# A change to a kernel

A Trainium2 kernel in raw Bass. Each change is traced through the code before it is run; then its result is given, and at the end why.

## The inputs

The reference program's inputs, by name, type and shape:

~~~text
r_dense_features: float32 [512, 128]
ids: int32 [512, 26]
tbl_0: float32 [12500, 128]
tbl_1: float32 [1000, 128]
tbl_2: float32 [1250, 128]
tbl_3: float32 [12500, 128]
tbl_4: float32 [125000, 128]
tbl_5: float32 [1250, 128]
tbl_6: float32 [12500, 128]
tbl_7: float32 [1250, 128]
tbl_8: float32 [1000, 128]
tbl_9: float32 [1250, 128]
tbl_10: float32 [1000, 128]
tbl_11: float32 [1250, 128]
tbl_12: float32 [12500, 128]
tbl_13: float32 [1000, 128]
tbl_14: float32 [12500, 128]
tbl_15: float32 [12500, 128]
tbl_16: float32 [1000, 128]
tbl_17: float32 [1250, 128]
tbl_18: float32 [1000, 128]
tbl_19: float32 [1250, 128]
tbl_20: float32 [12500, 128]
tbl_21: float32 [12500, 128]
tbl_22: float32 [1000, 128]
tbl_23: float32 [1250, 128]
tbl_24: float32 [1250, 128]
tbl_25: float32 [1250, 128]
W_top1: float32 [607, 512]
b_top1: float32 [512]
W_top2: float32 [512, 256]
b_top2: float32 [256]
W_top3: float32 [256, 1]
~~~

## The kernel

This version passes the check below.

~~~python
from contextlib import ExitStack, nullcontext
import concourse.bass as bass
from concourse import mybir
ALU = mybir.AluOpType
ACT = mybir.ActivationFunctionType
F32 = mybir.dt.float32
U32 = mybir.dt.uint32
F32R = mybir.dt.float32r
P = 128
QUAD = 32
def dlrm_tower_kernel(nc, dense, ids, tables, W1, b1, W2, b2, W3, out):
    B, D = dense.shape
    F = ids.shape[1]
    NV = F + 1
    NT = B // P
    N1 = W1.shape[1]
    N2 = W2.shape[1]
    N1T, N2T = N1 // P, N2 // P
    TH = NV // 3
    ZC = -(-2 * TH // 4)
    QUADS = [(g0, rows, first + g0, rest + g0)
             for rows, first, rest in ((2 * TH, 0, 2 * TH), (TH, 2 * TH, TH)) for g0 in (0, TH - ZC)]
    GS = 4
    CH = 32
    NCH = P // CH
    BG = CH // GS // 2
    NPK = 6
    small = min(tb.shape[0] for tb in tables)
    picks = [v for v in range(1, NV) if tables[v - 1].shape[0] == small][-NPK:]
    R = 8
    R_ACT = 1
    R_DVE = R - R_ACT
    LO_AT = 2
    KP = small // R
    assert KP * R == small and small <= 2048 and KP <= P and B <= 512 and len(picks) == NPK
    TPG = 4
    gathered_vs = [v for v in range(NV) if v not in picks]
    GROUPS = [gathered_vs[n:n + TPG] for n in range(0, len(gathered_vs), TPG)]
    NG = len(GROUPS)
    GPE = NG // 2
    assert D == P and B % (2 * P) == 0 and N1T == 4 and N2T == 2 and NG % 2 == 0
    assert NV == 3 * TH and TH <= 2 * ZC and BG * GS * NV <= 512
    def runs(vs):
        out, n = [], 0
        while n < len(vs):
            m = n + 1
            while m < len(vs) and vs[m] == vs[m - 1] + 1:
                m += 1
            out.append((n, vs[n], m - n))
            n = m
        return out
    dense_t = dense.rearrange("(p t) d -> p t d", t=NT)
    ids_t = ids.bitcast(U32).rearrange("(p t) f -> p t f", t=NT)
    with ExitStack() as ctx:
        def sb(name, shape, dt=F32):
            return ctx.enter_context(nc.sbuf_tensor(name, shape, dt))
        def psum(name, shape):
            return ctx.enter_context(nc.psum_tensor(name, shape, F32))
        def sem(name):
            return ctx.enter_context(nc.semaphore(name))
        def two(name):
            return [sem(name + "0"), sem(name + "1")]
        ident = sb("ident", [P, P])
        idx = sb("idx", [P, 2, F], U32)
        vecs = sb("vecs", [P, 2, NV, D])
        vecsT = sb("vecsT", [P, 2, P, QUAD])
        denseT = sb("denseT", [P, 2, P])
        Z = sb("Z", [P, ZC, P])
        Wz = sb("Wz", [P, ZC, N1])
        Wda = sb("Wda", [P, N1])
        Wdb = sb("Wdb", [P, N1])
        Wd = sb("Wd", [P, N1])
        W2s = sb("W2s", [P, N1T, N2])
        NR = N1T + 2 * N2T
        rows = sb("rows", [NR, P])
        cols = sb("cols", [P, NR])
        h1 = sb("h1", [P, N1T, P])
        h2 = sb("h2", [P, N2T, P])
        y = sb("y", [1, P, NT])
        zeros = sb("zeros", [P, N1])
        ids_all = sb("ids_all", [P, NT, F], U32)
        idsf = sb("idsf", [P, NT, F], F32R)
        ident_r = sb("ident_r", [P, P], F32R)
        row_no = sb("row_no", [P, R])
        row_neg = sb("row_neg", [P, R])
        wanted = sb("wanted", [KP, NPK, B])
        apart = sb("apart", [KP, R_ACT, B])
        table = sb("table", [KP, NPK, R, D])
        onehot = sb("onehot", [KP, 2, R, B], F32R)
        tab_hi = sb("tab_hi", [KP, NPK, R, D], F32R)
        tab_lo = sb("tab_lo", [KP, 2, R, D], F32R)
        picked = sb("picked", [P, NPK, B])
        tpb = psum("tpb", [P, 2, TPG * P])
        gram = psum("gram", [P, 2, 2, 512])
        mlp = psum("mlp", [P, 2, 512])
        l2_acc = [mlp[:, 0, 0:P], gram[:, 0, 0, 0:P]]
        l3_acc = mlp[0:1, 1, 0:P]
        idx_loaded = two("idx_loaded")
        dense_loaded = two("dense_loaded")
        gathered = [[sem(f"gathered{s}_{g}") for g in range(NG)] for s in range(2)]
        ids_all_loaded = sem("ids_all_loaded")
        idsf_ready = sem("idsf_ready")
        row_no_ready = sem("row_no_ready")
        table_loaded = [sem(f"table_loaded{u}") for u in range(NPK)]
        hi_ready = sem("hi_ready")
        lo_ready = sem("lo_ready")
        ids_spread = sem("ids_spread")
        wanted_ready = sem("wanted_ready")
        apart_ready = sem("apart_ready")
        onehot_dve = sem("onehot_dve")
        onehot_act = sem("onehot_act")
        selected = sem("selected")
        picked_ready = sem("picked_ready")
        ident_zero = sem("ident_zero")
        ident_ready = sem("ident_ready")
        zeros_ready = sem("zeros_ready")
        wz_zeroed = sem("wz_zeroed")
        pad_zeroed = sem("pad_zeroed")
        wz_loaded = sem("wz_loaded")
        wd_loaded = sem("wd_loaded")
        wd_ready = sem("wd_ready")
        w2_loaded = sem("w2_loaded")
        rows_loaded = sem("rows_loaded")
        cols_full = sem("cols_full")
        cols_ready = sem("cols_ready")
        tile_transposed = sem("tile_transposed")
        tp_full = two("tp_full")
        tp_copied = two("tp_copied")
        gram_full = sem("gram_full")
        rest_filled = two("rest_filled")
        gram_copied = two("gram_copied")
        l1_full = two("l1_full")
        h1_ready = two("h1_ready")
        l2_full = two("l2_full")
        h2_ready = two("h2_ready")
        l3_full = sem("l3_full")
        y_copied = sem("y_copied")
        y_stored = sem("y_stored")
        block = ctx.enter_context(nc.Block())
        SETUP_GROUPS = [[], [0], [1], [2], [3], [4, 5]] + [[]] * (NPK - 5)
        def wz_parts():
            def place(slot):
                k = 2 * (slot // TH) + (slot % TH >= ZC)
                return QUAD * k, slot % TH - QUADS[k][0]
            parts, row = [], D
            for x in range(NV - 1):
                n = NV - 1 - x
                if x < TH:
                    n0 = 2 * TH - x - 1
                    p0, g = place(x)
                    parts.append((Wz[p0 + x + 1:p0 + 2 * TH, g, :], W1[row:row + n0, :]))
                    for a, m in ((0, ZC), (ZC, TH - ZC)):
                        p0, g = place(TH + a)
                        parts.append((Wz[p0 + x:p0 + x + 1, g:g + m, :],
                                      W1[row + n0 + a:row + n0 + a + m, :].rearrange("(o g) n -> o g n", o=1)))
                else:
                    p0, g = place(x if x < 2 * TH else x - 2 * TH)
                    parts.append((Wz[p0 + x + 1:p0 + NV, g, :], W1[row:row + n, :]))
                row += n
            return parts
        def if_next(eng, i, s):
            return eng.If(i < NT // 2 - 1) if s else nullcontext()
        def after(i, s):
            return (i + 1, 0) if s else (i, 1)
        @block.sync
        def _(sp):
            def load_tile(t, s):
                sp.dma_start(idx[:, s, :], ids_t[:, t, :]).then_inc(idx_loaded[s], 16)
                sp.dma_start(vecs[:, s, 0, :], dense_t[:, t, :]).then_inc(dense_loaded[s], 16)
            def load_table(u):
                sp.dma_start(table[:, u], tables[picks[u] - 1].rearrange("(p r) d -> p r d", r=R)
                             ).then_inc(table_loaded[u], 16)
            sp.dma_start(ids_all[:], ids_t).then_inc(ids_all_loaded, 16)
            sp.dma_start(idx[:, 0, :], ids_t[:, 0, :]).then_inc(idx_loaded[0], 16)
            load_table(0)
            load_table(1)
            sp.dma_start(vecs[:, 0, 0, :], dense_t[:, 0, :]).then_inc(dense_loaded[0], 16)
            sp.dma_start(rows[0:N1T, :], b1.rearrange("(n p) -> n p", p=P)).then_inc(rows_loaded, 16)
            sp.dma_start(rows[N1T:N1T + N2T, :], b2.rearrange("(n p) -> n p", p=P)).then_inc(rows_loaded, 16)
            sp.dma_start(rows[N1T + N2T:NR, :], W3.rearrange("(n p) o -> n (p o)", p=P)).then_inc(rows_loaded, 16)
            for u in range(2, NPK):
                load_table(u)
            load_tile(1, 1)
            sp.dma_start(Wda[:], W1[0:D, :]).then_inc(wd_loaded, 16)
            sp.dma_start(Wdb[:], W1[W1.shape[0] - D:W1.shape[0], :]).then_inc(wd_loaded, 16)
            sp.wait_ge(wz_zeroed, 1)
            for dst, src in wz_parts():
                sp.dma_start(dst, src).then_inc(wz_loaded, 16)
            sp.dma_start(W2s[:], W2.rearrange("(k p) n -> p k n", p=P)).then_inc(w2_loaded, 16)
            with sp.Fori(1, NT // 2) as i:
                for s in range(2):
                    sp.wait_ge(tile_transposed, 2 * i + s - 1)
                    load_tile(2 * i + s, s)
            sp.wait_ge(y_copied, NT)
            sp.dma_start(out.rearrange("b o -> o b"), y[:].rearrange("o p t -> o (p t)")).then_inc(y_stored, 16)
            sp.wait_ge(y_stored, 16)
        @block.gpsimd
        def _(pool):
            nc.gpsimd.memset(ident[:], 0.0).then_inc(ident_zero, 1)
            nc.gpsimd.iota(row_no[:], [[1, R]], base=0, channel_multiplier=R,
                           allow_small_or_imprecise_dtypes=True).then_inc(row_no_ready, 1)
            nc.gpsimd.iota(row_neg[:], [[-1, R]], base=0, channel_multiplier=-R,
                           allow_small_or_imprecise_dtypes=True).then_inc(row_no_ready, 1)
            pool.wait_ge(ident_zero, 1)
            nc.gpsimd.affine_select(out=ident[:], in_=ident[:], compare_op=ALU.not_equal, fill=1.0, base=0,
                                    pattern=[[-1, P]], channel_multiplier=1).then_inc(ident_ready, 1)
            def gather(s):
                for g, vs in enumerate(GROUPS):
                    for v in vs:
                        if v:
                            nc.gpsimd.indirect_dma_start(
                                vecs[:, s, v, :], None, tables[v - 1],
                                bass.IndirectOffsetOnAxis(idx[:, s, v - 1:v], 0)).then_inc(gathered[s][g], 16)
            for s in range(2):
                pool.wait_ge(idx_loaded[s], 16)
                gather(s)
            with pool.Fori(1, NT // 2) as i:
                for s in range(2):
                    pool.wait_ge(tile_transposed, 2 * i + s - 1)
                    pool.wait_ge(idx_loaded[s], 16 * (i + 1))
                    gather(s)
        def copy_out(e, eng, copy, relu):
            def transposes(i, s, groups):
                for g in groups:
                    if g % 2 != e:
                        continue
                    eng.wait_ge(tp_full[e], GPE * (2 * i + s) + g // 2 + 1)
                    if g == 0:
                        copy(denseT[:, s, :], tpb[:, e, 0:P])
                    for n, v0, nv in runs(GROUPS[g]):
                        last = copy(vecsT[:, s, :, v0:v0 + nv],
                                    tpb[:, e, n * P:(n + nv) * P].rearrange("d (v b) -> d b v", v=nv))
                    last.then_inc(tp_copied[e], 1)
            def products(i, s):
                for ch in range(NCH):
                    eng.wait_ge(gram_full, NCH * (2 * i + s) + ch + 1)
                    def fill(j, k, n, c0):
                        src = gram[QUAD * j:QUAD * j + n, ch % 2, :, 0:BG * GS * NV].rearrange(
                            "r a (q j c) -> r j a q c", q=BG, j=GS)[:, j, :, :, c0:c0 + ZC]
                        dst = Z[QUAD * k:QUAD * k + n, :, CH * ch:CH * (ch + 1)].rearrange(
                            "r c (a q j) -> r j a q c", q=BG, j=GS)[:, j]
                        return copy(dst, src)
                    for j in (2 * e, 2 * e + 1):
                        for k, (g0, rows_first, first, rest) in enumerate(QUADS):
                            last = fill(j, k, QUAD, rest)
                        last.then_inc(rest_filled[e], 1)
                    for j in (0, 1):
                        eng.wait_ge(rest_filled[e], 2 * (NCH * (2 * i + s) + ch) + j + 1)
                        for k, (g0, rows_first, first, rest) in enumerate(QUADS):
                            last = fill(2 * e + j, k, rows_first, first)
                    last.then_inc(gram_copied[e], 1)
            def layer1(i, s):
                eng.wait_ge(l1_full[e], 2 * i + s + 1)
                for n in (2 * e, 2 * e + 1):
                    last = relu(h1[:, n, :], mlp[:, e, (n % 2) * P:(n % 2 + 1) * P], cols[:, n:n + 1])
                last.then_inc(h1_ready[e], 1)
            def layer2(i, s):
                eng.wait_ge(l2_full[e], 2 * i + s + 1)
                relu(h2[:, e, :], l2_acc[e], cols[:, N1T + e:N1T + e + 1]).then_inc(h2_ready[e], 1)
            return transposes, products, layer1, layer2
        @block.vector
        def _(dve):
            def relu(dst, src, bias):
                return nc.vector.tensor_scalar(dst, src, bias, 0.0, ALU.add, ALU.max)
            transposes, products, layer1, layer2 = copy_out(0, dve, nc.vector.tensor_copy, relu)
            nc.vector.memset(zeros[:], 0.0).then_inc(zeros_ready, 1)
            dve.wait_ge(zeros_ready, 1)
            for g in range(ZC):
                if g == ZC // 2:
                    dve.wait_ge(ids_all_loaded, 16)
                    nc.vector.tensor_copy(idsf[:], ids_all[:]).then_inc(idsf_ready, 1)
                    dve.wait_ge(ident_ready, 1)
                    nc.vector.tensor_copy(ident_r[:], ident[:]).then_inc(idsf_ready, 1)
                last = nc.vector.tensor_copy(Wz[:, g, :], zeros[:])
            last.then_inc(wz_zeroed, 1)
            dve.wait_ge(row_no_ready, 2)
            for u in range(NPK):
                dve.wait_ge(wanted_ready, u + 1)
                if u >= 2:
                    dve.wait_ge(selected, u - 1)
                for r in range(R_DVE):
                    nc.vector.tensor_scalar(onehot[:, u % 2, r, :], wanted[:, u, :], row_no[0:KP, r:r + 1],
                                            None, ALU.is_equal).then_inc(onehot_dve, 1)
                    if r == LO_AT:
                        dve.wait_ge(hi_ready, u + 1)
                        nc.vector.tensor_tensor(tab_lo[:, u % 2], table[:, u], tab_hi[:, u].bitcast(F32),
                                                ALU.subtract).then_inc(lo_ready, 1)
                if u == 0:
                    dve.wait_ge(cols_full, 1)
                    nc.vector.tensor_copy(cols[:], tpb[:, 0, 0:NR]).then_inc(cols_ready, 1)
                if u >= 2:
                    transposes(0, 0, SETUP_GROUPS[u - 1])
            transposes(0, 0, SETUP_GROUPS[NPK - 1])
            dve.wait_ge(wd_loaded, 32)
            nc.vector.tensor_tensor(Wd[:], Wda[:], Wdb[:], ALU.add).then_inc(wd_ready, 1)
            dve.wait_ge(cols_ready, 1)
            transposes(0, 0, SETUP_GROUPS[NPK])
            with dve.Fori(0, NT // 2) as i:
                for s in range(2):
                    products(i, s)
                    with if_next(dve, i, s):
                        transposes(*after(i, s), [0])
                    layer1(i, s)
                    layer2(i, s)
                    with if_next(dve, i, s):
                        transposes(*after(i, s), [2])
                    dve.wait_ge(l3_full, 2 * i + s + 1)
                    nc.vector.tensor_copy(y[:, :, bass.ds(2 * i + s, 1)].rearrange("o p t -> o (p t)"),
                                          l3_acc).then_inc(y_copied, 1)
                    with if_next(dve, i, s):
                        transposes(*after(i, s), range(3, NG))
        @block.scalar
        def _(act):
            def relu(dst, src, bias):
                return nc.scalar.activation(dst, src, ACT.Relu, bias=bias)
            transposes, products, layer1, layer2 = copy_out(1, act, nc.scalar.copy, relu)
            def place_picked(i, s):
                first = (2 * i + s) * P if isinstance(i, int) else nc.s_assert_within((2 * i + s) * P, 0, B - P)
                for u, v in enumerate(picks):
                    nc.scalar.copy(vecsT[:, s, :, v], picked[:, u, bass.ds(first, P)])
            act.wait_ge(zeros_ready, 1)
            for s in range(2):
                last = nc.scalar.copy(vecsT[:, s, 0:P // 2, NV:QUAD],
                                      zeros[:, 0:P // 2 * (QUAD - NV)].rearrange("p (b v) -> p b v", v=QUAD - NV))
                last = nc.scalar.copy(vecsT[:, s, P // 2:P, NV:QUAD],
                                      zeros[:, 0:P // 2 * (QUAD - NV)].rearrange("p (b v) -> p b v", v=QUAD - NV))
            last.then_inc(pad_zeroed, 1)
            act.wait_ge(row_no_ready, 2)
            def spread(u):
                act.wait_ge(ids_spread, u + 1)
                nc.scalar.copy(wanted[:, u, :], gram[0:KP, u // 2 % 2, u % 2, :]).then_inc(wanted_ready, 1)
            def high_part(u):
                act.wait_ge(table_loaded[u], 16)
                nc.scalar.copy(tab_hi[:, u], table[:, u]).then_inc(hi_ready, 1)
            def one_hot(u):
                if u >= 2:
                    act.wait_ge(selected, u - 1)
                if u >= 1:
                    act.wait_ge(onehot_act, R_ACT * u)
                act.wait_ge(wanted_ready, u + 1)
                for r in range(R_ACT):
                    nc.scalar.activation(apart[:, r, :], wanted[:, u, :], ACT.Abs,
                                         bias=row_neg[0:KP, R_DVE + r:R_DVE + r + 1]).then_inc(apart_ready, 1)
                for r in range(R_ACT):
                    act.wait_ge(apart_ready, R_ACT * u + r + 1)
                    nc.scalar.activation(onehot[:, u % 2, R_DVE + r, :], apart[:, r, :], ACT.Relu,
                                         bias=1.0, scale=-1.0).then_inc(onehot_act, 1)
            def keep_picked(u):
                act.wait_ge(selected, u + 1)
                nc.scalar.copy(picked[:, u, :], mlp[:, u % 2, :]).then_inc(picked_ready, 1)
            spread(0)
            high_part(0)
            spread(1)
            for u in range(NPK):
                one_hot(u)
                if u + 1 < NPK:
                    high_part(u + 1)
                if u + 2 < NPK:
                    spread(u + 2)
                if u >= 1:
                    keep_picked(u - 1)
            transposes(0, 0, [1])
            keep_picked(NPK - 1)
            transposes(0, 0, [3])
            act.wait_ge(cols_ready, 1)
            act.wait_ge(picked_ready, NPK)
            place_picked(0, 0)
            transposes(0, 0, [5])
            with act.Fori(0, NT // 2) as i:
                for s in range(2):
                    products(i, s)
                    with if_next(act, i, s):
                        transposes(*after(i, s), [1])
                        place_picked(*after(i, s))
                    layer1(i, s)
                    layer2(i, s)
                    with if_next(act, i, s):
                        transposes(*after(i, s), range(3, NG))
        @block.tensor
        def _(pe):
            def transposes(i, s, groups):
                t = 2 * i + s
                for g in groups:
                    e = g % 2
                    if isinstance(i, int) and GPE * t + g // 2 == 0:
                        pass
                    else:
                        pe.wait_ge(tp_copied[e], GPE * t + g // 2)
                    if g == 0:
                        pe.wait_ge(dense_loaded[s], 16 * (i + 1))
                    pe.wait_ge(gathered[s][g], 16 * (len(GROUPS[g]) - (g == 0)) * (i + 1))
                    for n, v in enumerate(GROUPS[g]):
                        last = nc.tensor.transpose(tpb[:, e, n * P:(n + 1) * P], vecs[:, s, v, :], ident[:])
                    last.then_inc(tp_full[e], 1)
            def dense_layer1(s):
                for n in range(N1T):
                    nc.tensor.matmul(mlp[:, n // 2, (n % 2) * P:(n % 2 + 1) * P], Wd[:, n * P:(n + 1) * P],
                                     denseT[:, s, :], start=(n % 2 == 0), stop=False, skip_group_check=True)
            def products(i, s):
                t = 2 * i + s
                for e in range(2):
                    pe.wait_ge(tp_copied[e], GPE * (t + 1))
                for ch in range(NCH):
                    if ch >= 2:
                        for e in range(2):
                            pe.wait_ge(gram_copied[e], NCH * t + ch - 1)
                    for m in range(CH // GS):
                        b = CH * ch + GS * m
                        o = (m % BG) * GS * NV
                        last = nc.tensor.matmul(
                            gram[:, ch % 2, m // BG, o:o + GS * NV],
                            vecsT[:, s, b:b + GS, :].rearrange("d b v -> d (b v)"),
                            vecsT[:, s, b:b + GS, 0:NV], start=True, stop=True)
                        if ch == 0 and m == 0:
                            last.then_inc(tile_transposed, 1)
                    last.then_inc(gram_full, 1)
            def layers12(i, s):
                t = 2 * i + s
                for e in range(2):
                    pe.wait_ge(gram_copied[e], NCH * (t + 1))
                pe.wait_ge(wz_loaded, 16 * len(wz_parts()))
                for n in range(N1T):
                    for g in range(ZC):
                        last = nc.tensor.matmul(mlp[:, n // 2, (n % 2) * P:(n % 2 + 1) * P],
                                                Wz[:, g, n * P:(n + 1) * P], Z[:, g, :], start=False,
                                                stop=(g == ZC - 1), skip_group_check=True)
                    if n % 2:
                        last.then_inc(l1_full[n // 2], 1)
                pe.wait_ge(w2_loaded, 16)
                for half in range(2):
                    pe.wait_ge(h1_ready[half], t + 1)
                    for e in range(N2T):
                        for n in (2 * half, 2 * half + 1):
                            last = nc.tensor.matmul(l2_acc[e], W2s[:, n, e * P:(e + 1) * P], h1[:, n, :],
                                                    start=(n == 0), stop=(n == N1T - 1))
                        if half:
                            last.then_inc(l2_full[e], 1)
            def layer3(i, s):
                for e in range(N2T):
                    pe.wait_ge(h2_ready[e], 2 * i + s + 1)
                    last = nc.tensor.matmul(l3_acc, cols[:, N1T + N2T + e:N1T + N2T + e + 1],
                                            h2[:, e, :], start=(e == 0), stop=(e == N2T - 1))
                last.then_inc(l3_full, 1)
            pe.wait_ge(ident_ready, 1)
            pe.wait_ge(idsf_ready, 2)
            def spread(u):
                if u >= 4:
                    pe.wait_ge(wanted_ready, u - 3)
                for t in range(NT):
                    last = nc.tensor.matmul(gram[:, u // 2 % 2, u % 2, t * P:(t + 1) * P],
                                            idsf[:, t, picks[u] - 1:picks[u]].to_broadcast([P, P]), ident_r[:],
                                            start=True, stop=True)
                last.then_inc(ids_spread, 1)
            for u in range(3):
                spread(u)
            pe.wait_ge(rows_loaded, 48)
            nc.tensor.transpose(tpb[:, 0, 0:NR], rows[:], ident[0:NR, 0:NR]).then_inc(cols_full, 1)
            for u in range(NPK):
                if 1 <= u < NPK - 2:
                    spread(u + 2)
                if u >= 2:
                    pe.wait_ge(picked_ready, u - 1)
                pe.wait_ge(hi_ready, u + 1)
                for r in range(R):
                    if r < R_DVE:
                        pe.wait_ge(onehot_dve, R_DVE * u + r + 1)
                    else:
                        pe.wait_ge(onehot_act, R_ACT * u + r - R_DVE + 1)
                    nc.tensor.matmul(mlp[:, u % 2, :], tab_hi[:, u, r, :], onehot[:, u % 2, r, :],
                                     start=(r == 0), stop=False)
                    if r == LO_AT:
                        pe.wait_ge(lo_ready, u + 1)
                    for q in range(LO_AT + 1) if r == LO_AT else [r] if r > LO_AT else []:
                        last = nc.tensor.matmul(mlp[:, u % 2, :], tab_lo[:, u % 2, q, :], onehot[:, u % 2, q, :],
                                                start=False, stop=(q == R - 1))
                last.then_inc(selected, 1)
                if u == 0:
                    pe.wait_ge(cols_ready, 1)
                transposes(0, 0, SETUP_GROUPS[u])
            transposes(0, 0, SETUP_GROUPS[NPK])
            pe.wait_ge(picked_ready, NPK)
            pe.wait_ge(wd_ready, 1)
            dense_layer1(0)
            pe.wait_ge(pad_zeroed, 1)
            pe.wait_ge(wanted_ready, NPK)
            with pe.Fori(0, NT // 2) as i:
                for s in range(2):
                    products(i, s)
                    with if_next(pe, i, s):
                        transposes(*after(i, s), [0, 1])
                    layers12(i, s)
                    with if_next(pe, i, s):
                        transposes(*after(i, s), [2])
                    layer3(i, s)
                    with if_next(pe, i, s):
                        transposes(*after(i, s), range(3, NG))
                        pe.wait_ge(y_copied, 2 * i + s + 1)
                        dense_layer1(1 - s)
_TABLES = [f'tbl_{f}' for f in range(26)]
_INS = ['r_dense_features', 'ids'] + _TABLES + ['W_top1', 'b_top1', 'W_top2', 'b_top2', 'W_top3']
def kernel(**inputs):
    import numpy as np
    import concourse.bacc as bacc
    from concourse.bass_utils import run_bass_kernel_spmd
    nc = bacc.Bacc("TRN2", target_bir_lowering=False, num_devices=1)
    arrays, aps = {}, {}
    for name in _INS:
        a = np.ascontiguousarray(inputs[name])
        arrays[f"in_{name}_dram"] = a
        aps[name] = nc.dram_tensor(f"in_{name}_dram", a.shape, mybir.dt.from_np(a.dtype), kind="ExternalInput").ap()
    out = nc.dram_tensor("out_0_dram", (aps['ids'].shape[0], 1), F32, kind="ExternalOutput").ap()
    dlrm_tower_kernel(nc, aps['r_dense_features'], aps['ids'], [aps[t] for t in _TABLES], aps['W_top1'],
                      aps['b_top1'], aps['W_top2'], aps['b_top2'], aps['W_top3'], out)
    r = run_bass_kernel_spmd(nc, [arrays], core_ids=[0])
    return r.results[0]["out_0_dram"]
~~~

## The check

Each version is built for the chip and then run in the instruction-level simulator with its race detector on. The run must end, and the outputs must be finite and agree with the reference within bounds. A version can fail by a data race, a semaphore race, a deadlock, NaN or inf, wrong values, a read of memory that it has not written, or a refusal by the build. The simulator fills memory that was never written with NaN and refuses most reads of bytes that still belong to an earlier tile.

## Change 1, to the kernel above

~~~diff
--- before.py
+++ after.py
@@ -93,6 +93,7 @@
         tpb = psum("tpb", [P, 2, TPG * P])
         gram = psum("gram", [P, 2, 2, 512])
         mlp = psum("mlp", [P, 2, 512])
+        spread_ids = ([gram[:, n // 2, n % 2, :] for n in range(4)] + [tpb[:, n, :] for n in range(2)])[:NPK]
         l2_acc = [mlp[:, 0, 0:P], gram[:, 0, 0, 0:P]]
         l3_acc = mlp[0:1, 1, 0:P]
         idx_loaded = two("idx_loaded")
@@ -137,7 +138,8 @@
         y_copied = sem("y_copied")
         y_stored = sem("y_stored")
         block = ctx.enter_context(nc.Block())
-        SETUP_GROUPS = [[], [0], [1], [2], [3], [4, 5]] + [[]] * (NPK - 5)
+        SETUP_GROUPS = [[], [0], [1], [2], [3], [4, 5]]
+        assert len(SETUP_GROUPS) == NPK and NPK <= 6
         def wz_parts():
             def place(slot):
                 k = 2 * (slot // TH) + (slot % TH >= ZC)
@@ -219,6 +221,8 @@
                     pool.wait_ge(tile_transposed, 2 * i + s - 1)
                     pool.wait_ge(idx_loaded[s], 16 * (i + 1))
                     gather(s)
+        blocks = [(j, k) for j in range(GS) for k in range(4)]
+        SHARES = [[blocks[0:4], blocks[4:7]], [blocks[7:12], blocks[12:16]]]
         def copy_out(e, eng, copy, relu):
             def transposes(i, s, groups):
                 for g in groups:
@@ -240,14 +244,14 @@
                         dst = Z[QUAD * k:QUAD * k + n, :, CH * ch:CH * (ch + 1)].rearrange(
                             "r c (a q j) -> r j a q c", q=BG, j=GS)[:, j]
                         return copy(dst, src)
-                    for j in (2 * e, 2 * e + 1):
-                        for k, (g0, rows_first, first, rest) in enumerate(QUADS):
-                            last = fill(j, k, QUAD, rest)
+                    for share in SHARES[e]:
+                        for j, k in share:
+                            last = fill(j, k, QUAD, QUADS[k][3])
                         last.then_inc(rest_filled[e], 1)
-                    for j in (0, 1):
-                        eng.wait_ge(rest_filled[e], 2 * (NCH * (2 * i + s) + ch) + j + 1)
-                        for k, (g0, rows_first, first, rest) in enumerate(QUADS):
-                            last = fill(2 * e + j, k, rows_first, first)
+                    for n, share in enumerate(SHARES[e]):
+                        eng.wait_ge(rest_filled[e], 2 * (NCH * (2 * i + s) + ch) + n + 1)
+                        for j, k in share:
+                            last = fill(j, k, QUADS[k][1], QUADS[k][2])
                     last.then_inc(gram_copied[e], 1)
             def layer1(i, s):
                 eng.wait_ge(l1_full[e], 2 * i + s + 1)
@@ -287,14 +291,12 @@
                                                 ALU.subtract).then_inc(lo_ready, 1)
                 if u == 0:
                     dve.wait_ge(cols_full, 1)
-                    nc.vector.tensor_copy(cols[:], tpb[:, 0, 0:NR]).then_inc(cols_ready, 1)
-                if u >= 2:
+                    nc.vector.tensor_copy(cols[:], mlp[:, 1, 0:NR]).then_inc(cols_ready, 1)
+                if u >= 1:
                     transposes(0, 0, SETUP_GROUPS[u - 1])
-            transposes(0, 0, SETUP_GROUPS[NPK - 1])
             dve.wait_ge(wd_loaded, 32)
             nc.vector.tensor_tensor(Wd[:], Wda[:], Wdb[:], ALU.add).then_inc(wd_ready, 1)
-            dve.wait_ge(cols_ready, 1)
-            transposes(0, 0, SETUP_GROUPS[NPK])
+            transposes(0, 0, SETUP_GROUPS[NPK - 1])
             with dve.Fori(0, NT // 2) as i:
                 for s in range(2):
                     products(i, s)
@@ -314,10 +316,9 @@
             def relu(dst, src, bias):
                 return nc.scalar.activation(dst, src, ACT.Relu, bias=bias)
             transposes, products, layer1, layer2 = copy_out(1, act, nc.scalar.copy, relu)
-            def place_picked(i, s):
+            def place_picked(i, s, u):
                 first = (2 * i + s) * P if isinstance(i, int) else nc.s_assert_within((2 * i + s) * P, 0, B - P)
-                for u, v in enumerate(picks):
-                    nc.scalar.copy(vecsT[:, s, :, v], picked[:, u, bass.ds(first, P)])
+                nc.scalar.copy(vecsT[:, s, :, picks[u]], picked[:, u, bass.ds(first, P)])
             act.wait_ge(zeros_ready, 1)
             for s in range(2):
                 last = nc.scalar.copy(vecsT[:, s, 0:P // 2, NV:QUAD],
@@ -328,7 +329,7 @@
             act.wait_ge(row_no_ready, 2)
             def spread(u):
                 act.wait_ge(ids_spread, u + 1)
-                nc.scalar.copy(wanted[:, u, :], gram[0:KP, u // 2 % 2, u % 2, :]).then_inc(wanted_ready, 1)
+                nc.scalar.copy(wanted[:, u, :], spread_ids[u][0:KP]).then_inc(wanted_ready, 1)
             def high_part(u):
                 act.wait_ge(table_loaded[u], 16)
                 nc.scalar.copy(tab_hi[:, u], table[:, u]).then_inc(hi_ready, 1)
@@ -350,28 +351,30 @@
                 nc.scalar.copy(picked[:, u, :], mlp[:, u % 2, :]).then_inc(picked_ready, 1)
             spread(0)
             high_part(0)
-            spread(1)
+            for u in range(1, NPK):
+                spread(u)
             for u in range(NPK):
                 one_hot(u)
                 if u + 1 < NPK:
                     high_part(u + 1)
-                if u + 2 < NPK:
-                    spread(u + 2)
                 if u >= 1:
                     keep_picked(u - 1)
-            transposes(0, 0, [1])
+                    if u == 1:
+                        act.wait_ge(cols_ready, 1)
+                    act.wait_ge(picked_ready, u)
+                    place_picked(0, 0, u - 1)
+                    transposes(0, 0, SETUP_GROUPS[u - 1])
             keep_picked(NPK - 1)
-            transposes(0, 0, [3])
-            act.wait_ge(cols_ready, 1)
             act.wait_ge(picked_ready, NPK)
-            place_picked(0, 0)
-            transposes(0, 0, [5])
+            place_picked(0, 0, NPK - 1)
+            transposes(0, 0, SETUP_GROUPS[NPK - 1])
             with act.Fori(0, NT // 2) as i:
                 for s in range(2):
                     products(i, s)
                     with if_next(act, i, s):
                         transposes(*after(i, s), [1])
-                        place_picked(*after(i, s))
+                        for u in range(NPK):
+                            place_picked(*after(i, s), u)
                     layer1(i, s)
                     layer2(i, s)
                     with if_next(act, i, s):
@@ -392,8 +395,8 @@
                     for n, v in enumerate(GROUPS[g]):
                         last = nc.tensor.transpose(tpb[:, e, n * P:(n + 1) * P], vecs[:, s, v, :], ident[:])
                     last.then_inc(tp_full[e], 1)
-            def dense_layer1(s):
-                for n in range(N1T):
+            def dense_layer1(s, e):
+                for n in (2 * e, 2 * e + 1):
                     nc.tensor.matmul(mlp[:, n // 2, (n % 2) * P:(n % 2 + 1) * P], Wd[:, n * P:(n + 1) * P],
                                      denseT[:, s, :], start=(n % 2 == 0), stop=False, skip_group_check=True)
             def products(i, s):
@@ -443,21 +446,15 @@
                 last.then_inc(l3_full, 1)
             pe.wait_ge(ident_ready, 1)
             pe.wait_ge(idsf_ready, 2)
-            def spread(u):
-                if u >= 4:
-                    pe.wait_ge(wanted_ready, u - 3)
+            for u in range(NPK):
                 for t in range(NT):
-                    last = nc.tensor.matmul(gram[:, u // 2 % 2, u % 2, t * P:(t + 1) * P],
+                    last = nc.tensor.matmul(spread_ids[u][:, t * P:(t + 1) * P],
                                             idsf[:, t, picks[u] - 1:picks[u]].to_broadcast([P, P]), ident_r[:],
                                             start=True, stop=True)
                 last.then_inc(ids_spread, 1)
-            for u in range(3):
-                spread(u)
             pe.wait_ge(rows_loaded, 48)
-            nc.tensor.transpose(tpb[:, 0, 0:NR], rows[:], ident[0:NR, 0:NR]).then_inc(cols_full, 1)
+            nc.tensor.transpose(mlp[:, 1, 0:NR], rows[:], ident[0:NR, 0:NR]).then_inc(cols_full, 1)
             for u in range(NPK):
-                if 1 <= u < NPK - 2:
-                    spread(u + 2)
                 if u >= 2:
                     pe.wait_ge(picked_ready, u - 1)
                 pe.wait_ge(hi_ready, u + 1)
@@ -476,18 +473,18 @@
                 last.then_inc(selected, 1)
                 if u == 0:
                     pe.wait_ge(cols_ready, 1)
+                    pe.wait_ge(wanted_ready, NPK)
                 transposes(0, 0, SETUP_GROUPS[u])
-            transposes(0, 0, SETUP_GROUPS[NPK])
+            pe.wait_ge(wd_ready, 1)
             pe.wait_ge(picked_ready, NPK)
-            pe.wait_ge(wd_ready, 1)
-            dense_layer1(0)
+            dense_layer1(0, 0)
             pe.wait_ge(pad_zeroed, 1)
-            pe.wait_ge(wanted_ready, NPK)
             with pe.Fori(0, NT // 2) as i:
                 for s in range(2):
                     products(i, s)
                     with if_next(pe, i, s):
                         transposes(*after(i, s), [0, 1])
+                    dense_layer1(s, 1)
                     layers12(i, s)
                     with if_next(pe, i, s):
                         transposes(*after(i, s), [2])
@@ -495,7 +492,7 @@
                     with if_next(pe, i, s):
                         transposes(*after(i, s), range(3, NG))
                         pe.wait_ge(y_copied, 2 * i + s + 1)
-                        dense_layer1(1 - s)
+                        dense_layer1(1 - s, 0)
 _TABLES = [f'tbl_{f}' for f in range(26)]
 _INS = ['r_dense_features', 'ids'] + _TABLES + ['W_top1', 'b_top1', 'W_top2', 'b_top2', 'W_top3']
 def kernel(**inputs):
~~~

### Trace

1. Hunks in order.
 - `spread_ids`: six [P,512] views, four gram banks and two tpb banks.
 - `SETUP_GROUPS`: six entries plus an assert.
 - `SHARES`: splits the 16 (j,k) Z fills 7 to DVE and 9 to ACT; touches gram, Z, `rest_filled`.
 - DVE: cols read from `mlp[:, 1, 0:NR]`; setup transposes from u>=1; the wait on `cols_ready` goes.
 - ACT: `place_picked` takes u; all spreads move ahead of the one-hots; setup transposes move inside the u loop.
 - PE: `dense_layer1(s, e)` does one mlp bank; six spreads up front without waits; `wanted_ready` waited at u == 0; dense bank 1 moves into each tile.

2. Shapes. The 27 vectors minus 6 picks leave 21 gathered, so there are 6 groups (the last holds one), NG=6 and GPE=3. `wanted` is [KP,6,B], and the old copy took a 512-wide bank into it, so B=512 and NT=4. Each `spread_ids[u]` is 512 fp32 = 2 KiB, one bank. PE writes four 128-column pieces, and ACT reads `spread_ids[u][0:KP]` as [KP,512]. ACT may read PSUM. No new allocation is made.

3. Could a spread overwrite something unread? Banks: u=0..3 the four gram banks, u=4 tpb 0, u=5 tpb 1. Each is its first use, so no wait is due. ACT reads after `act.wait_ge(ids_spread, u + 1)`. The next tpb write is group 0, at PE u=1, after `pe.wait_ge(wanted_ready, NPK)` at u == 0, and `SETUP_GROUPS[0]` is empty. The next gram write is `products`, later still. PE writes and ACT reads meanwhile lie in different banks. Closed.

4. cols in mlp bank 1. PE transposes rows there and increments `cols_full`; u=0 products go to mlp bank 0. DVE copies and increments `cols_ready`. PE waits `cols_ready` after u=0, before u=1 writes bank 1. Is the DVE read of its own cols as a relu scalar still ordered, with its wait deleted? The Trainium skill warns, on VectorE, that a same-engine read-after-write needs a semaphore. One exists indirectly: PE waits `cols_ready`, then completes u=1 and raises `selected` to 2; DVE at u=3 waits `selected` >= 2, long before `layer1`. ACT waits `cols_ready` itself at u=1. Closed.

5. Setup progress by hand. PE issues groups after u: 1:[0], 2:[1], 3:[2], 4:[3], 5:[4,5].
 - DVE takes group 0 at u=2 and 2 at u=4, then 4 after the loop; each time its one-hots for that u come first.
 - ACT takes group 1 at u=3 (after `keep_picked(2)`, `selected` >= 3), group 3 at u=5, and 5 at the end.
 - PE group 2 after u=3 needs `tp_copied[0]` >= 1, from DVE u=2. Group 3 after u=4 needs `tp_copied[1]` >= 1, from ACT u=3. Groups 4 and 5 need 2 on each: DVE u=4, ACT u=5.
 - PE u=4 needs `picked_ready` 3, `hi_ready` 5 and `onehot_act` 5. ACT gives 3 picks at its u=3 before blocking on group 1, which PE issues after u=2; then `one_hot(4)` follows.
 - PE u=5 needs `picked_ready` 4, from ACT u=4, and `hi_ready` 6, from the same trip; `one_hot(5)` needs `selected` 4, already met.
 No cycle was found. At u=1 ACT waits `cols_ready`, which needs only DVE u=0 and the PE rows transpose. Closed.

6. `place_picked(0, 0, u - 1)` reads `picked[:, u-1]` after `act.wait_ge(picked_ready, u)`; u increments exist by then, all from ACT. All six placements precede ACT's group 5 copy, whose increment makes `tp_copied[1]` 3, which `products` waits for. In the loop, six placements come after group 1 and before `range(3, NG)`, so group 5 again covers them. `vecsT[:, 1-s]` was last read by the previous tile, and PE order through `tp_full[1]` covers that. The range assertion is now made once per u; same arguments, same bounds.

7. `dense_layer1(s, 1)`: bank 1, n=2 with start, n=3 without; the first clears the bank's bits and the second overwrites its clear columns. Tile 0: bank 1 was last read by `keep_picked(5)`, covered by `picked_ready` NPK. Later tiles: bank 1 held `l3_acc`, covered by `y_copied` waited in the previous tile. It precedes `layers12`, which accumulates with `start=False`. `denseT[:, s]` came from group 0 of the same tile, covered by `tp_copied`; the intervening transposes make DVE fill the other slot, 1-s. The call is outside `if_next`, so the last tile also gets it. Bank 0 for the next tile starts after `h2_ready[0]` and `y_copied`. For tile 0, `denseT` is visible since PE already waited `tp_copied[0]` >= 2, and `Wd` by `wd_ready`. Closed.

8. `SHARES`: DVE has j=0 k=0..3, then j=1 k=0..2. ACT has j=1 k=3 with j=2 k=0..3, then j=3 k=0..3. That covers 16 blocks once each. The indices `QUADS[k][3]`, `[1]`, `[2]` are rest, rows and first, as unpacked before. Z writes are disjoint by (quadrant k, column residue j). Within an engine the `first` pass of share n waits `2*(NCH*t+ch)+n+1`: two increments per chunk, chunk 0 waits 1 and 2, chunk 1 waits 3 and 4, tile 3 chunk 3 waits 31 and 32. The share rewritten is the share counted. `gram_copied` still rises once per chunk per engine.

9. Do DVE and ACT now meet in PSUM? Both read quadrant 1 (partitions 32..63) of the gram banks of `ch % 2`: DVE for k=0..2, ACT for k=3. Previously DVE used quadrants 0 and 1 and ACT 2 and 3. Nothing orders these reads. The Trainium skill on PSUM says that two engines in one bank and quadrant at once collide, reads included. So on silicon this is a real hazard if they coincide. In issue order, ACT takes (1,3) first in its pass while DVE starts with four j=0 fills; at the `first` pass DVE again starts on j=0 after 7 fills, ACT on (1,3) after 9. Roughly balanced engines keep them apart, though no wait guarantees it.

10. Whether the check reports this is not settled by the printed text. No byte there is written while read: PE's next write of the bank waits both `gram_copied`. Two reads change no value, so a detector of conflicting accesses needing a write has nothing to report; one that models read collisions would report step 9.

11. Every semaphore has the same incrementing engine as before, and waits match counts. Values, initialisation and progress all close. The riskiest new access is the unordered pair of reads in gram quadrant 1; its bytes are protected from writers by `pe.wait_ge(gram_copied[e], NCH * t + ch - 1)`, and only a read-against-read bank check could object. The forecast is a pass, with a PSUM bank conflict as the main alternative.

Verdict before the run: it passes the check (chance of passing: 63 in 100).

### Result

The version failed with a data race.

~~~text
PsumBankConflict: PSUM bank conflict (core 0): Activation READ(gram) and the earlier DVE READ(gram) both use PSUM bank 2, partitions 32-63, and nothing orders them: the earlier instruction is DVE instruction #72 and engine Activation is only synchronized with DVE instructions through #65.
Prior Instruction I-502 : DVE TensorCopy out=[dt.float32@Z_set+40961:[[640, 32], [4, 8], [128, 5]]] in=[dt.float32@gram_set+65572:[[2048, 32], [512, 2], [108, 4], [1, 5]]]  update:S[rest_filled0]++1
Current Instruction I-893 : ACT TensorCopy wait:S[gram_full]>=R[Activation_tmp_890] out=[dt.float32@Z_set+61441:[[640, 32], [4, 8], [128, 5]]] in=[dt.float32@gram_set+65576:[[2048, 32], [512, 2], [108, 4], [1, 5]]] 
~~~

## Trying a fix

Step 9 found it. DVE I-502 is block (1,2), ACT I-893 block (1,3); both read partitions 32-63 of bank 2. `blocks[7:12]` sets it off. A wait on `gram_copied[0]` before ACT's two reads of (1,3), moved last, orders them and keeps seven and nine.

~~~diff
--- before.py
+++ after.py
@@ -223,5 +223,5 @@
                     gather(s)
         blocks = [(j, k) for j in range(GS) for k in range(4)]
-        SHARES = [[blocks[0:4], blocks[4:7]], [blocks[7:12], blocks[12:16]]]
+        SHARES = [[blocks[0:4], blocks[4:7]], [blocks[8:12], blocks[12:16]]]
         def copy_out(e, eng, copy, relu):
             def transposes(i, s, groups):
@@ -250,7 +250,13 @@
                         last.then_inc(rest_filled[e], 1)
                     for n, share in enumerate(SHARES[e]):
-                        eng.wait_ge(rest_filled[e], 2 * (NCH * (2 * i + s) + ch) + n + 1)
+                        eng.wait_ge(rest_filled[e], (2 + e) * (NCH * (2 * i + s) + ch) + n + 1)
                         for j, k in share:
                             last = fill(j, k, QUADS[k][1], QUADS[k][2])
+                    if e:
+                        j, k = blocks[7]
+                        eng.wait_ge(gram_copied[0], NCH * (2 * i + s) + ch + 1)
+                        fill(j, k, QUAD, QUADS[k][3]).then_inc(rest_filled[e], 1)
+                        eng.wait_ge(rest_filled[e], 3 * (NCH * (2 * i + s) + ch) + 3)
+                        last = fill(j, k, QUADS[k][1], QUADS[k][2])
                     last.then_inc(gram_copied[e], 1)
             def layer1(i, s):
~~~

ACT reads quadrant 1 only after DVE's last read of that chunk. DVE returns to those banks two chunks later, behind `gram_copied[1]`, PE and `gram_full`. ACT now raises `rest_filled[1]` three times per chunk, and its waits count by three. DVE needs nothing from ACT inside a chunk, so no cycle arises. A later DVE increment follows the counted one, as with PE's waits. The remaining risk is a second fault in the setup, which the first could have hidden. Chance of passing: 88 in 100.

The patched version passed the check.

The run confirms that the check accepts the 7 and 9 split once ACT's two fills of (1,3) wait for `gram_copied[0]`; the patched version was not run on a chip. This cures the fault: `blocks[4:7]` ends DVE's chunk, so the wait marks its last quadrant 1 read. It gives up the overlap of those two fills with DVE's fills of the same chunk. No other printed place needs mending.

## Why change 1 failed

The deciding rule is on the Trainium skill's PSUM page, and the check enforces it: two engines may not access one bank and 32-partition quadrant at once, reads against reads included. `rest_filled[e]` is each engine's own count and `gram_full` comes from PE, so neither ordered DVE's reads of a chunk against ACT's reads of the same chunk.

Before the change, `for j in (2 * e, 2 * e + 1)` kept the engines apart by place: DVE read quadrants 0 and 1, ACT 2 and 3, so no order was needed.

A run on a chip could go wrong: where the reads coincide, the page gives `PSUM_COLLISION` and mostly wrong data for the colliding readers. Whether they coincide here was not tried on a chip.

The trace in hindsight. Step 9 found the pair of reads and the missing order, then softened it with "Roughly balanced engines keep them apart". No timing supported that, and it is not an order. The same step had already cited the rule that reads collide.

The forecast went wrong in what it took from step 10. "Two reads change no value, so a detector of conflicting accesses needing a write has nothing to report" is true, but it speaks only of an ordinary data-race rule; the forecast took that half although the same sentence added that a detector modelling read collisions would report step 9. The unordered pair should have decided the verdict.

Step 11 then leaned on `pe.wait_ge(gram_copied[e], NCH * t + ch - 1)`, which orders PE's writes after both engines' reads and does nothing between DVE and ACT within one chunk.

Step 8's count of sixteen blocks and its semaphore values hold for the failing version, but it checked only Z and the waits.

To carry over. When PSUM accesses are redivided among engines, list the bank and 32-partition quadrant that each engine reads or writes. Two unordered accesses by different engines to the same quadrant of the same bank are a conflict, even if both only read.
